# A change to a kernel

A Trainium2 kernel in raw Bass for eight cores. Each change is traced through the code before it is run; then its result is given, and at the end why.

## The inputs

From the reference program:

~~~python
kernel_name = 'mk_sandwich_d1_jaxref_2048_6850a5'
def setup_inputs(seed: int = 0):
    np.random.seed(seed)
    _w = jnp.asarray
    def _L0_attn_setup():
        import jax, jax.numpy as jnp
        import numpy as np
        HEADS = 16
        key = jax.random.key(seed)
        ks = jax.random.split(key, 5)
        B, T, D = (2, 2048, 2048)
        s = 0.02
        return {'x': jax.random.normal(ks[0], (B, T, D), dtype=jnp.float32), 'Wq': jax.random.normal(ks[1], (D, D), dtype=jnp.float32) * s, 'Wk': jax.random.normal(ks[2], (D, D), dtype=jnp.float32) * s, 'Wv': jax.random.normal(ks[3], (D, D), dtype=jnp.float32) * s, 'Wo': jax.random.normal(ks[4], (D, D), dtype=jnp.float32) * s}
    _L0_attn_in = _L0_attn_setup()
    def _L0_ffn_setup():
        import jax, jax.numpy as jnp
        import numpy as np
        D_MODEL = 2048
        D_EXPERT = 8192
        EPS = 1e-08
        def ternary_quant(w):
            scale = jnp.mean(jnp.abs(w)) + EPS
            q = jnp.clip(jnp.round(w / scale), -1.0, 1.0) * scale
            return w + jax.lax.stop_gradient(q - w)
        key = jax.random.key(seed)
        k_x, k_up, k_gate, k_down = jax.random.split(key, 4)
        std_in = 1.0 / np.sqrt(D_MODEL)
        std_exp = 1.0 / np.sqrt(D_EXPERT)
        return {'x': jax.random.normal(k_x, (4, 2048, D_MODEL), dtype=jnp.float32), 'W_up': jax.random.normal(k_up, (D_EXPERT, D_MODEL), dtype=jnp.float32) * std_in, 'W_gate': jax.random.normal(k_gate, (D_EXPERT, D_MODEL), dtype=jnp.float32) * std_in, 'W_down': jax.random.normal(k_down, (D_MODEL, D_EXPERT), dtype=jnp.float32) * std_exp}
    _L0_ffn_in = _L0_ffn_setup()
    _d = {
        "L0_attn_x": _L0_attn_in["x"],
        "L0_attn_Wq": _L0_attn_in["Wq"],
        "L0_attn_Wk": _L0_attn_in["Wk"],
        "L0_attn_Wv": _L0_attn_in["Wv"],
        "L0_attn_Wo": _L0_attn_in["Wo"],
        "L0_ffn_W_up": _L0_ffn_in["W_up"],
        "L0_ffn_W_gate": _L0_ffn_in["W_gate"],
        "L0_ffn_W_down": _L0_ffn_in["W_down"],
    }
    _x0 = _d["L0_attn_x"]
    _d["L0_attn_x"] = jax.random.normal(jax.random.fold_in(jax.random.key(seed), 1), (4, 2048, 2048), dtype=_x0.dtype)
    del _x0
    return _d
~~~

## The kernel

This version passes the check below. Parts that the changes do not touch are left out, as marked.

~~~python
import math
import numpy as np
import ml_dtypes
import concourse.bass as bass
import concourse.mybir as mybir
F32 = mybir.dt.float32
BF16 = mybir.dt.bfloat16
AF = mybir.ActivationFunctionType
ALU = mybir.AluOpType
AX = mybir.AxisListType
BF = ml_dtypes.bfloat16
class Par:
    def __init__(self, T=2048, D=2048, E=8192, B=4, NG=2, SUPER=8):
        self.T, self.D, self.E, self.B = T, D, E, B
        self.H = D // 128
        self.TT = T // 128
        self.QT = self.TT // 2
        self.TQ = T // 2
        self.DC = D // 128
        self.EC = E // 128
# ... lines 21 to 23 left out
        self.SUPER = min(SUPER, self.EC)
        assert self.EC % self.SUPER == 0
        self.NSUP = self.EC // self.SUPER
# ... lines 27 to 39 left out
def core_consts(par: Par, parity: int):
    TT, TQ = par.TT, par.TQ
# ... lines 42 to 50 left out
    for c in range(TT):
        if par.n_c[c] == 0:
            continue
        last = par.prefix(parity, c)[-1]
# ... lines 55 to 66 left out
    return dict(masks=masks.astype(BF), Gmat=G.astype(BF),
                counts=counts.astype(BF), Umat=U.astype(BF),
                ident=np.eye(128, dtype=np.float32))
def host_layouts(par, Wq, Wk, Wv, Wo, Wup, Wgate, Wdown):
    DC, EC, D = par.DC, par.EC, par.D
    def colmajor(Wm):
        a = Wm.reshape(DC, 128, DC, 128)
        return np.ascontiguousarray(a.transpose(2, 1, 0, 3)).reshape(DC, 128, D)
# ... lines 75 to 91 stand in the diff
    WkL = nc.dram_tensor("WkL", [DC, 128, D], F32, kind="ExternalInput").ap()
    WvR = nc.dram_tensor("WvR", [DC, 128, D], F32, kind="ExternalInput").ap()
    WoR = nc.dram_tensor("WoR", [DC, 128, D], F32, kind="ExternalInput").ap()
    UpL = nc.dram_tensor("UpL", [EC, 128, D], F32, kind="ExternalInput").ap()
    GateL = nc.dram_tensor("GateL", [EC, 128, D], F32, kind="ExternalInput").ap()
    DownR = nc.dram_tensor("DownR", [EC, 128, D], F32, kind="ExternalInput").ap()
    masks_in = nc.dram_tensor("masks", [TT, 128, 128], BF16, kind="ExternalInput").ap()
    G_in = nc.dram_tensor("Gmat", [TT, TQ], BF16, kind="ExternalInput").ap()
# ... lines 100 to 102 left out
    out_d = nc.dram_tensor("out", [TQ, D], F32, kind="ExternalOutput").ap()
    x1_spill = nc.dram_tensor("x1_spill", [TQ, D], F32, kind="Internal").ap()
    den_spill = nc.dram_tensor("den_spill", [H, TQ], F32, kind="Internal").ap()
    def at(handle, name, shape, dt, delta=0):
        addr = nc.lookup_mloc(handle).addr + delta
        return nc.alloc_sbuf_tensor_at(name, list(shape), dt, offset=addr).ap()
# ... lines 109 to 138 stand in the diff
    def sb(name, shape, dt=F32):
# ... lines 140 to 159 stand in the diff
    rstd = [sb(f"rstd{i}", (128, 1)) for i in range(3)]
    sc_misc = sb("sc_misc", (1, 8), F32)
    s_up = sb("s_up", (128, 8), F32)
    s_gate = sb("s_gate", (128, 8), F32)
    s_down = sb("s_down", (128, 8), F32)
    epsd = sb("epsd", (128, 1), F32)
    epsb = sb("epsb", (128, 1), F32)
    epsp = sb("epsp", (128, 1), F32)
    issq = sb("issq", (128, 1), F32)
    R01 = nc.alloc_psum_tensor("R01", [128, 2048], F32).ap()
    R23 = nc.alloc_psum_tensor("R23", [128, 2048], F32).ap()
    psS = [R01[:, 0:1024], R01[:, 1024:2048]]
    psOH, psDen = R23[:, 0:1024], R23[:, 1024:2048]
# ... lines 173 to 179 stand in the diff
    hq_Tv = hq_T.rearrange("p (c t) -> p c t", c=DC)
    h2_Tv = h2_T.rearrange("p (c t) -> p c t", c=DC)
    S = nc.alloc_semaphore
    c_in = S("c_in")
    c_v, c_a = S("c_v"), S("c_a")
    l1_x, l1_y = [S(f"l1_x{i}") for i in range(3)], [S(f"l1_y{i}") for i in range(3)]
    l1_st, l1_mv, l1_ln, l1_rs = S("l1_st"), S("l1_mv"), S("l1_ln"), S("l1_rs")
    l1_nm, l1_xn, l1_tr = S("l1_nm"), S("l1_xn"), S("l1_tr")
# ... lines 188 to 198 left out
    sv, sp = S("sv"), S("sp")
    wo_in = [S("wo_in0"), S("wo_in1")]
    wm, we = S("wm"), S("we")
    x2_x, x2_y = [S(f"x2_x{i}") for i in range(3)], [S(f"x2_y{i}") for i in range(3)]
    x2_s, x2_t = [S(f"x2_s{i}") for i in range(3)], [S(f"x2_t{i}") for i in range(3)]
    a_st, a_mv, a_ln, a_rs, a_nm, a_xn, a_x1 = [S("a_" + n) for n in ("st", "mv", "ln", "rs", "nm", "xn", "x1")]
    b_st, b_mv, b_ln, b_rs, b_nm, b_xn, b_tr = [S("b_" + n) for n in ("st", "mv", "ln", "rs", "nm", "xn", "tr")]
# ... lines 206 to 217 stand in the diff
        return 2 * nb + tb
    def pj_k(gi, hh, tb):
        return 2 * DC + 24 * gi + 4 * hh + tb
    def pj_v(gi, st):
# ... lines 222 to 227 stand in the diff
        ec, wi = divmod(i, 3)
        return wi, ec, absP[:, wi * 72 + ec:wi * 72 + ec + 1]
    def abs_q(nb):
        return [2 * nb, 2 * nb + 1]
    def abs_k(gi, hh):
# ... lines 233 to 236 left out
    with nc.Block() as blk:
        @blk.sync
        def _(sy):
            for i in range(NT1):
                if i >= 3:
                    sy.wait_ge(l1_tr, 4 * (i - 2))
                sy.dma_start(out=xt[i % 3][:, 0:hD], in_=x1_src(i)[:, 0:hD]).then_inc(l1_x[i % 3], 16)
            for i in range(NABS):
                wi, ec, _ = abs_of(i)
                if i < 2:
                    sy.wait_ge(l1_tr, 4 * (NT1 - 2 + i))
                else:
                    sy.wait_ge(ab_f[i % 2], i // 2)
                src = (UpL, GateL, DownR)[wi]
                sy.dma_start(out=xt[i % 2], in_=src[ec]).then_inc(ab_x[i % 2], 16)
            for h in range(H):
                sy.wait_ge(ds, 16 * (h + 1))
                if h >= 2:
                    sy.wait_ge(bc, h - 1)
                sy.dma_start(out=den_r[h % 2], in_=den_spill[h:h + 1, :]).then_inc(dr[h % 2], 16)
            def ld2(qk):
                if qk < 2:
                    sy.wait_ge(ab_f[qk], NABS // 2)
                elif qk == 2:
                    sy.wait_ge(wm, 4 * DC)
                else:
                    sy.wait_ge(b_tr, 4 * (qk - 2))
                sy.dma_start(out=xt[qk % 3][:, 0:hD],
                             in_=xq[qk * 128:(qk + 1) * 128, 0:hD]).then_inc(x2_x[qk % 3], 16)
            ld2(0)
            ld2(1)
# ... lines 268 to 304 stand in the diff
                        in_=masks_in.rearrange("c p n -> p c n")).then_inc(c_in, 16)
            g.dma_start(out=G_b[:, :], in_=G_in[:, :]).then_inc(c_in, 16)
            g.dma_start(out=counts_b[:, :], in_=counts_in[:, :]).then_inc(c_in, 16)
            g.dma_start(out=U_b.rearrange("p (c n) -> p c n", c=TT),
                        in_=U_in.rearrange("c p n -> p c n")).then_inc(c_in, 16)
            g.dma_start(out=ident_b[:, :], in_=ident_in[:, :]).then_inc(c_in, 16)
            for i in range(NT1):
                if i >= 3:
                    g.wait_ge(l1_tr, 4 * (i - 2))
                g.dma_start(out=xt[i % 3][:, hD:D], in_=x1_src(i)[:, hD:D]).then_inc(l1_y[i % 3], 16)
            def ld_w(src, pair):
                g.dma_start(out=wpair[pair][0], in_=src[:, 0:hD]).then_inc(w_in[pair], 16)
                g.dma_start(out=wpair[pair][1], in_=src[:, hD:D]).then_inc(w_in[pair], 16)
# ... lines 318 to 342 left out
            for db in range(4):
                for dc in range(DC):
                    j = db * DC + dc
                    if j >= 2:
                        g.wait_ge(wm, j - 1)
                    g.dma_start(out=wos[j % 2][:, 0:512],
                                in_=WoR[dc][:, db * 512:(db + 1) * 512]).then_inc(wo_in[j % 2], 16)
            def ld2(qk):
                if qk < 2:
                    g.wait_ge(ab_f[qk], NABS // 2)
                elif qk == 2:
                    g.wait_ge(wm, 4 * DC)
                else:
                    g.wait_ge(b_tr, 4 * (qk - 2))
                g.dma_start(out=xt[qk % 3][:, hD:D],
                            in_=xq[qk * 128:(qk + 1) * 128, hD:D]).then_inc(x2_y[qk % 3], 16)
            ld2(0)
            ld2(1)
# ... lines 361 to 405 stand in the diff
            v.memset(epsp[:, :], 1.0).then_inc(c_v, 1)
            for k, add in enumerate((D24, -1.0, -D24)):
                v.wait_ge(c_v, k + 1)
                v.tensor_single_scalar(epsp[:, :], epsp[:, :], add, ALU.add).then_inc(c_v, 1)
            for buf, val in ((ones128, 1.0), (onesrow, 1.0), (onescol, 1.0),
                             (epsb, 1e-5), (issq, float(T))):
                v.memset(buf[:, :], val).then_inc(c_v, 1)
            v.wait_ge(c_v, 8)
            v.tensor_single_scalar(epsb[:, :], epsb[:, :], 2.526212491824791e-13, ALU.add).then_inc(c_v, 1)
            def st1(i):
# ... lines 416 to 425 left out
                v.bn_aggr(mv[i % 3][:, :], stats[:, 0:24]).then_inc(l1_mv, 1)
# ... lines 427 to 491 left out
            def step(ins):
                nonlocal n_sv
                ins.then_inc(sv, 1)
                n_sv += 1
                v.wait_ge(sv, n_sv)
# ... lines 497 to 515 left out
            step(v.tensor_single_scalar(sc_misc[:, 0:3], sc_misc[:, 0:3], p.QEPS, ALU.add))
            v.wait_ge(sp, 2)
            for buf, col in ((s_up, 0), (s_gate, 1), (s_down, 2)):
                s_ps = psS[1][:, col:col + 1]
                for dst, mul in ((0, -1.0), (1, 0.5), (2, -0.5)):
                    step(v.tensor_single_scalar(buf[:, dst:dst + 1], s_ps, mul, ALU.mult))
                step(v.tensor_single_scalar(buf[:, 3:4], s_ps, epsp[:, 0:1], ALU.mult))
# ... lines 523 to 529 stand in the diff
                v.wait_ge(wm, DC * (db + 1))
                for qk in range(QT):
                    v.tensor_copy(attn_out[:, qk * D + db * 512:qk * D + (db + 1) * 512], bank[qk]).then_inc(we, 1)
            def ao(qk):
                return attn_out[:, qk * D:(qk + 1) * D]
            def st_a(qk):
# ... lines 536 to 539 left out
                v.wait_ge(we, 4 * QT)
                for c in range(4):
                    b = v.bn_stats(stats[:, c * 6:c * 6 + 6], ao(qk)[:, c * 512:(c + 1) * 512])
                b.then_inc(a_st, 1)
                v.wait_ge(a_st, qk + 1)
# ... lines 545 to 550 stand in the diff
                v.wait_ge(a_rs, qk + 1)
                v.wait_ge(a_mv, qk + 1)
                if qk >= 3:
                    v.wait_ge(b_xn, qk - 2)
                v.tensor_scalar(nmr[r][:, :], mv[r][:, 0:1], -1.0, rstd[r][:, 0:1],
                                ALU.mult, ALU.mult).then_inc(a_nm, 1)
# ... lines 557 to 559 left out
                v.tensor_add(xt[r], xt[r], ao(qk)).then_inc(a_x1, 1)
# ... lines 561 to 563 left out
                v.wait_ge(a_mv, min(qk + 2, QT))
# ... lines 565 to 568 left out
                v.bn_aggr(mv[r][:, :], stats[:, 0:24]).then_inc(b_mv, 1)
                v.wait_ge(b_rs, qk + 1)
                v.wait_ge(b_mv, qk + 1)
                v.tensor_scalar(nmr[r][:, :], mv[r][:, 0:1], -1.0, rstd[r][:, 0:1],
                                ALU.mult, ALU.mult).then_inc(b_nm, 1)
                for grp in (0, 2):
# ... lines 575 to 643 stand in the diff
                v.wait_ge(f_rs, qk + 1)
                v.wait_ge(f_mv, qk + 1)
                if qk >= 3:
                    v.wait_ge(f_xn, qk - 2)
                v.tensor_scalar(nmr[r][:, :], mv[r][:, 0:1], -1.0, rstd[r][:, 0:1],
# ... lines 649 to 658 stand in the diff
            s.activation(issq[:, :], issq[:, :], AF.Ln).then_inc(c_a, 1)
            s.wait_ge(c_a, 1)
            s.activation(issq[:, :], issq[:, :], AF.Exp, scale=-0.5).then_inc(c_a, 1)
            def rs1(i):
                r = rstd[i % 3]
# ... lines 664 to 666 left out
                s.activation(r[:, :], mv[i % 3][:, 1:2], AF.Ln, bias=epsb[:, 0:1]).then_inc(l1_ln, 1)
                s.wait_ge(l1_ln, i + 1)
                s.activation(r[:, :], r[:, :], AF.Exp, scale=-0.5).then_inc(l1_rs, 1)
            s.wait_ge(c_v, 10)
            rs1(0)
            for i in range(NT1):
                s.wait_ge(l1_nm, i + 1)
                s.wait_ge(l1_rs, i + 1)
                s.activation(xt[i % 3], xt[i % 3], AF.Identity, bias=nmr[i % 3][:, 0:1],
                             scale=rstd[i % 3][:, 0:1]).then_inc(l1_xn, 1)
# ... lines 677 to 684 left out
            def absum(tiles):
                for i in tiles:
                    wi, ec, col = abs_of(i)
                    if wi == 2:
                        s.wait_ge(ab_x[i % 2], 16 * (i // 2 + 1))
                        s.activation(xt[i % 2], xt[i % 2], AF.Abs, accum_out=col).then_inc(ab_f[i % 2], 1)
            for nb in range(DC):
                absum(abs_q(nb))
            for gi in range(NGRP):
                for hh in range(NG):
                    absum(abs_k(gi, hh))
                for hh in range(NG):
                    h = gi * NG + hh
                    for c in range(TT):
# ... lines 699 to 703 left out
                        s.activation(strip[c % 2][:, 0:cols], psS[c % 2][:, 0:cols], AF.Exp).then_inc(sx, 1)
# ... lines 705 to 708 left out
                    s.activation(den_f[:, :], den_f[:, :], AF.Exp, scale=-1.0).then_inc(di, 1)
            def rs(n, of_mv, of_ln, of_rs, rot, bias):
                s.wait_ge(of_mv, n + 1)
                s.activation(rstd[rot][:, :], mv[rot][:, 1:2], AF.Ln, bias=bias).then_inc(of_ln, 1)
                s.wait_ge(of_ln, n + 1)
# ... lines 714 to 719 stand in the diff
                s.wait_ge(a_nm, qk + 1)
                s.wait_ge(a_rs, qk + 1)
                s.activation(ao(qk), ao(qk), AF.Identity, bias=nmr[r][:, 0:1],
                             scale=rstd[r][:, 0:1]).then_inc(a_xn, 1)
                if qk + 1 < QT:
# ... lines 725 to 731 left out
                s.wait_ge(x2_t[r], 16 * (qk // 3 + 1))
                s.activation(xt[r], xt[r], AF.Identity, bias=nmr[r][:, 0:1],
                             scale=rstd[r][:, 0:1]).then_inc(b_xn, 1)
                for grp in (1, 3):
# ... lines 736 to 774 stand in the diff
                        s.wait_ge(f_nm, qk - 1)
                    rs(qk + 1, f_mv, f_ln, f_rs, (qk + 1) % 3, epsd[:, 0:1])
        @blk.tensor
        def _(t):
            t.wait_ge(c_in, 80)
            for i in range(NT1):
                t.wait_ge(l1_xn, i + 1)
                for grp in range(4):
                    half = grp % 2
                    used = 2 * i + grp // 2
                    if used:
                        t.wait_ge(l1_ev[half], used)
                    for j in range(4):
                        dc = grp * 4 + j
                        ins = t.transpose(psTr[half][:, j * 128:(j + 1) * 128],
                                          xt[i % 3][:, dc * 128:(dc + 1) * 128], ident_b[:, :])
                    ins.then_inc(l1_tr, 1)
# ... lines 792 to 794 left out
            def proj(n, rhs, tb, pair):
                if n >= 8:
                    t.wait_ge(ev, n - 7)
                for dc in range(DC):
                    wsl = wpair[pair][dc // 8]
                    ins = t.matmul(bank[n % 8], wsl[:, (dc % 8) * 128:(dc % 8 + 1) * 128],
# ... lines 801 to 807 left out
            for gi in range(NGRP):
# ... lines 809 to 817 left out
                for st in range(TT):
                    n = pj_v(gi, st)
                    t.wait_ge(ev, n - 7)
                    for dc in range(DC):
                        ins = t.matmul(bank[n % 8][:, 0:gw], h_Tv[:, dc, st * 128:(st + 1) * 128],
# ... lines 823 to 826 left out
                for c in range(TT):
                    ins = t.matmul(psDen[0:TT, 0:gw], U_b[:, c * TT:(c + 1) * TT],
# ... lines 829 to 831 left out
                for hh in range(NG):
# ... lines 833 to 846 left out
                    for c in range(TT):
# ... lines 848 to 857 left out
                        for qb in range((cols + 511) // 512):
                            wdt = min(512, cols - qb * 512)
                            ins = t.matmul(psDen[:, qb * 512:qb * 512 + wdt], ones128[:, :],
# ... lines 861 to 864 left out
                        for qb in range((cols + 511) // 512):
                            wdt = min(512, cols - qb * 512)
                            ins = t.matmul(psOH[:, qb * 512:qb * 512 + wdt],
# ... lines 868 to 871 left out
                    for qb in range(2):
                        ins = t.matmul(psOH[:, qb * 512:(qb + 1) * 512],
# ... lines 874 to 879 left out
            for h in range(H):
# ... lines 881 to 883 left out
                for qb in range(2):
                    ins = t.matmul((psDen, psOH)[h % 2][:, qb * 512:(qb + 1) * 512], onesrow[0:1, :],
# ... lines 886 to 891 left out
            t.matmul(psS[0][0:1, 0:6], onescol[:, :], ap6, start=True, stop=True,
                     skip_group_check=True).then_inc(sp, 1)
            t.wait_ge(sv, 18)
            t.matmul(psS[1][:, 0:3], onesrow[0:1, :], sc_misc[0:1, 0:3], start=True, stop=True,
                     skip_group_check=True).then_inc(sp, 1)
            t.wait_ge(om, H)
            t.wait_ge(sv, 42)
            for db in range(4):
                for dc in range(DC):
                    j = db * DC + dc
                    t.wait_ge(wo_in[j % 2], 16 * (j // 2 + 1))
                    for qk in range(QT):
                        if dc == 0 and db > 0:
                            t.wait_ge(we, QT * (db - 1) + qk + 1)
                        ins = t.matmul(bank[qk], outheads[:, dc * TQ + qk * 128:dc * TQ + (qk + 1) * 128],
                                       wos[j % 2][:, 0:512], start=(dc == 0), stop=(dc == DC - 1),
                                       skip_group_check=True)
                    ins.then_inc(wm, 1)
            t.wait_ge(we, 4 * QT)
            for qk in range(QT):
                t.wait_ge(b_xn, qk + 1)
                for grp in range(4):
                    half = grp % 2
                    used = 2 * qk + grp // 2
                    if used:
                        t.wait_ge(b_ev[half], used)
                    for j in range(4):
                        dc = grp * 4 + j
                        ins = t.transpose(psTr[half][:, j * 128:(j + 1) * 128],
                                          xt[qk % 3][:, dc * 128:(dc + 1) * 128], ident_b[:, :])
# ... lines 922 to 955 stand in the diff
    WqL, WkL, WvR, WoR, UpL, GateL, DownR = lay
    consts = [core_consts(par, parity) for parity in (0, 1)]
    in_maps, perms = [], []
    for core in range(2 * par.B):
        b, parity = core // 2, core % 2
        own = par.owned[parity]
        perm = np.concatenate([np.arange(g * 128, (g + 1) * 128) for g in own])
        perms.append(perm)
        cc = consts[parity]
        in_maps.append(dict(
            xs=x[b], xq=np.ascontiguousarray(x[b][perm]),
            WqL=WqL, WkL=WkL, WvR=WvR, WoR=WoR,
            UpL=UpL, GateL=GateL, DownR=DownR,
# ... lines 969 to 990 left out
~~~

## The check

Each version is built for the chip and then run in the instruction-level simulator with its race detector on. The run must end, and the outputs must be finite and agree with the reference within bounds. A version can fail by a data race, a semaphore race, a deadlock, NaN or inf, wrong values, a read of memory that it has not written, or a refusal by the build. The simulator fills memory that was never written with NaN and refuses most reads of bytes that still belong to an earlier tile. The race detector takes semaphore waits and drains, with what follows from them, as order. Queue order serves between TensorE's matmuls and transposes, except in the row-tile case below; on another engine it does not order a compute instruction's write after an earlier compute instruction's read, whatever the distance. It also counts as data races, when nothing orders them, two engines on one PSUM bank and 32-partition quadrant, reads included; two matmuls from different row tiles of one tiling mode into one bank and quadrant; and two Pool instructions in which different Q7 cores both read or both write the same 16 partitions, the cores being counted from each operand's start partition. A wait on an engine's compute instruction covers its earlier compute instructions. Most reads of SBUF or PSUM bytes last written under another tensor's name are refused, padding included.

## Change 1, to the kernel above

~~~diff
--- before.py
+++ after.py
@@ -75,17 +75,22 @@
     def up_tiles(Wm):
         a = Wm.reshape(EC, 128, DC, 128)
         return np.ascontiguousarray(a.transpose(0, 3, 2, 1)).reshape(EC, 128, D)
+    def down_slabs(Wm):
+        a = np.ascontiguousarray(Wm.T).reshape(EC // 4, 4, 128, 4, D // 4)
+        return np.ascontiguousarray(a.transpose(3, 0, 2, 1, 4)).reshape(EC, 128, D)
     return (colmajor(Wq), colmajor(Wk),
             np.ascontiguousarray(Wv.reshape(DC, 128, D)),
             np.ascontiguousarray(Wo.reshape(DC, 128, D)),
             up_tiles(Wup), up_tiles(Wgate),
-            np.ascontiguousarray(np.ascontiguousarray(Wdown.T).reshape(EC, 128, D)))
+            down_slabs(Wdown))
 def build_program(p: Par):
     nc = bass.Bass("TRN2", target_bir_lowering=False)
     D, T, TQ, TT, QT, DC, EC = p.D, p.T, p.TQ, p.TT, p.QT, p.DC, p.EC
     H, NG, NGRP, SUPER, NSUP = p.H, p.NG, p.NGRP, p.SUPER, p.NSUP
     hD = D // 2
     gw = NG * 128
+    NGR = EC // 2
+    LASTG, LASTQ = 3, 8
     xs = nc.dram_tensor("xs", [T, D], F32, kind="ExternalInput").ap()
     xq = nc.dram_tensor("xq", [TQ, D], F32, kind="ExternalInput").ap()
     WqL = nc.dram_tensor("WqL", [DC, 128, D], F32, kind="ExternalInput").ap()
@@ -109,30 +114,28 @@
     arena_a_h = nc.alloc_sbuf_tensor("arena_a", [128, DC * T], BF16)
     h_T = arena_a_h.ap()
     attn_out = at(arena_a_h, "attn_out", (128, QT * D), F32)
-    down_acc = at(arena_a_h, "down_acc", (128, QT * D), F32)
-    arena_b = nc.alloc_sbuf_tensor("arena_b", [128, DC * TQ], BF16).ap()
-    hq_T = outheads = ternDown = arena_b
-    arena_c = nc.alloc_sbuf_tensor("arena_c", [128, H * TQ], BF16).ap()
-    Qb = h2_T = arena_c
+    x1f = [at(arena_a_h, f"x1f{i}", (128, D), F32, delta=4 * i * D) for i in range(QT)]
+    arena_bc_h = nc.alloc_sbuf_tensor("arena_bc", [128, DC * TQ + H * TQ], BF16)
+    arena_bc = arena_bc_h.ap()
+    hq_T = outheads = arena_bc[:, 0:DC * TQ]
+    Qb = h2_T = arena_bc[:, DC * TQ:DC * TQ + H * TQ]
+    fs_ = [at(arena_bc_h, f"fs{i}", (128, hD), F32, delta=4 * i * hD) for i in range(4)]
+    fsUp, fsGt = fs_[0:2], fs_[2:4]
+    tt_ = [at(arena_bc_h, f"tt{i}", (128, D), BF16, delta=16 * hD + 2 * i * D) for i in range(4)]
+    tUp, tGt = tt_[0:2], tt_[2:4]
+    down_out = at(arena_bc_h, "down_out", (128, QT * 3 * 512), F32, delta=16 * hD)
+    fsDn = [fsUp[0], fsGt[0], fsUp[1], fsGt[1]]
     o1, o2, o3 = NG * T, NG * T + TT * gw, NG * T + TT * gw + DC * gw
     d_attn = o3 + 2 * TQ + TT * 128
-    d_ffn = SUPER * TQ + 4 * D
-    arena_d_h = nc.alloc_sbuf_tensor("arena_d", [128, max(d_attn, d_ffn, 8192)], BF16)
+    arena_d_h = nc.alloc_sbuf_tensor("arena_d", [128, d_attn], BF16)
     arena_d = arena_d_h.ap()
     Kg, Vg, wvg = arena_d[:, 0:o1], arena_d[:, o1:o2], arena_d[:, o2:o3]
     bc_sb = at(arena_d_h, "bc_sb", (128, TQ), F32, delta=2 * o3)
     den_f = at(arena_d_h, "den_f", (1, TQ), F32, delta=2 * o3)
     masks_b = arena_d[:, o3 + 2 * TQ:o3 + 2 * TQ + TT * 128]
-    s0 = SUPER * TQ
-    hidden = arena_d[:, 0:s0]
-    tUp = [arena_d[:, s0 + i * D:s0 + (i + 1) * D] for i in (0, 1)]
-    tGt = [arena_d[:, s0 + i * D:s0 + (i + 1) * D] for i in (2, 3)]
     arena_x_h = nc.alloc_sbuf_tensor("arena_x", [128, 3 * D], F32)
     arena_x = arena_x_h.ap()
     xt = [arena_x[:, i * D:(i + 1) * D] for i in range(3)]
-    fsUp = [arena_x[:, i * hD:(i + 1) * hD] for i in (0, 1)]
-    fsGt = [arena_x[:, i * hD:(i + 1) * hD] for i in (2, 3)]
-    fsDn = [arena_x[:, i * hD:(i + 1) * hD] for i in (4, 5)]
     wqk = [at(arena_x_h, f"wqk{i}", (128, hD), BF16, delta=(8 + i) * D) for i in range(4)]
     wpair = [(wqk[0], wqk[1]), (wqk[2], wqk[3])]
     wos = [at(arena_x_h, f"wos{i}", (128, D), BF16, delta=(8 + 2 * i) * D) for i in (0, 1)]
@@ -140,20 +143,29 @@
         return nc.alloc_sbuf_tensor(name, list(shape), dt).ap()
     strip = [sb("stripA", (128, QT * 128), BF16), sb("stripB", (128, QT * 128), BF16)]
     silu_t = sb("silu_t", (128, TQ), BF16)
-    den_r = [sb("den_fA", (1, TQ)), sb("den_fB", (1, TQ))]
-    counts_b = sb("counts_b", (1, TQ), BF16)
+    den_h = nc.alloc_sbuf_tensor("den_fAB", [128, 2 * TQ], F32)
+    den_r = [den_h.ap()[0:1, 0:TQ], den_h.ap()[0:1, TQ:2 * TQ]]
+    counts_h = nc.alloc_sbuf_tensor("counts_b", [128, TQ], BF16)
+    counts_b = counts_h.ap()[0:1, :]
     G_b_h = nc.alloc_sbuf_tensor("G_b", [TT, TQ], BF16)
     G_b = G_b_h.ap()
     qmC = at(G_b_h, "qmC", (128, hD), BF16)
     qm_sign = [strip[0], qmC]
-    qm_down = strip[1]
+    hid = [at(arena_a_h, f"hidA{i}", (128, TQ), BF16, delta=2 * i * TQ) for i in range(32)] + \
+          [at(arena_d_h, f"hidD{i}", (128, TQ), BF16, delta=2 * i * TQ) for i in range(16)] + \
+          [at(arena_x_h, f"hidX{i}", (128, TQ), BF16, delta=2 * i * TQ) for i in range(12)] + \
+          [at(den_h, f"hidN{i}", (128, TQ), BF16, delta=2 * i * TQ) for i in range(4)]
+    tdn = [strip[1], counts_h.ap(), sb("tdn2", (128, TQ), BF16), silu_t]
+    tdl = [at(arena_d_h, f"tdl{i}", (128, TQ), BF16, delta=2 * i * TQ) for i in range(LASTQ)]
     U_b = sb("U_b", (128, TT * TT), BF16)
     ident_b = sb("ident_b", (128, 128), F32)
     ones128 = sb("ones128", (128, 128), BF16)
     onesrow = sb("onesrow", (1, 128), F32)
     onescol = sb("onescol", (128, 1), F32)
     vsufT = sb("vsufT", (TT, gw), BF16)
-    absP = sb("absP", (128, 3 * 72), F32)
+    absP_h = nc.alloc_sbuf_tensor("absP", [128, 3 * 72], F32)
+    absP = absP_h.ap()
+    fstats = at(absP_h, "fstats", (128, 24 * QT), F32)
     stats = sb("stats", (128, 24), F32)
     mv = [sb(f"mv{i}", (128, 2)) for i in range(3)]
     nmr = [sb(f"nmr{i}", (128, 1)) for i in range(3)]
@@ -173,7 +185,7 @@
     psTr = [R01[:, 0:512], R23[:, 0:512]]
     bank = [R01[:, i * 512:(i + 1) * 512] for i in range(4)] + \
            [R23[:, i * 512:(i + 1) * 512] for i in range(4)]
-    psDown = [R01, R23]
+    bankD = [bank[i] for i in (0, 1, 4, 5, 2, 3, 6, 7)]
     psUp = [psS[0], psS[1]]
     psGt = [psOH, psDen]
     h_Tv = h_T.rearrange("p (c t) -> p c t", c=DC)
@@ -206,12 +218,12 @@
     b_ev = [S("b_ev0"), S("b_ev1")]
     fu_x = [S("fu_x0"), S("fu_x1")]
     fg_x = [S("fg_x0"), S("fg_x1")]
-    fd_x = [S("fd_x0"), S("fd_x1")]
-    sg, ta, tl, tq, td = S("sg"), S("ta"), S("tl"), S("tq"), S("td")
-    uu, gg, si, hd, dm, ac = S("uu"), S("gg"), S("si"), S("hd"), S("dm"), S("ac")
-    f_x, f_y = [S(f"f_x{i}") for i in range(3)], [S(f"f_y{i}") for i in range(3)]
+    fd_x = [S(f"fd_x{i}") for i in range(4)]
+    sg, ta, dg, td = S("sg"), S("ta"), S("dg"), S("td")
+    uu, gg, si, hd, dmg, dmt, ac = S("uu"), S("gg"), S("si"), S("hd"), S("dmg"), S("dmt"), S("ac")
+    f_x = [S(f"f_x{i}") for i in range(QT)]
     f_st, f_mv, f_ln, f_rs, f_nm, f_xn, f_ad = [S("f_" + n) for n in ("st", "mv", "ln", "rs", "nm", "xn", "ad")]
-    f_s, f_t = [S(f"f_s{i}") for i in range(3)], [S(f"f_t{i}") for i in range(3)]
+    f_s, f_t = S("f_s"), S("f_t")
     NT1 = TT + QT
     NABS = 3 * EC
     def pj_q(nb, tb):
@@ -222,6 +234,21 @@
         return 2 * DC + 24 * gi + 8 + st
     def w_count(load):
         return 32 * (load // 2 + 1)
+    def last(db):
+        return LASTQ if db == 3 else LASTG
+    def down_at(n):
+        db, gr = divmod(n, NGR)
+        if db == 3 and gr >= NGR - LASTQ:
+            return db, gr, tdl[gr - (NGR - LASTQ)]
+        return db, gr, tdn[n % 4]
+    def down_read(n):
+        db, gr = divmod(n, NGR)
+        if gr < NGR - last(db):
+            return dmg, db * (NGR - LASTG) + gr + 1
+        return dmt, QT * (db + 1)
+    def down_src(n):
+        db, gr = divmod(n, NGR)
+        return DownR[db * (EC // 4) + gr // 2][:, (gr % 2) * hD:(gr % 2 + 1) * hD]
     def x1_src(i):
         return xs[i * 128:(i + 1) * 128, :] if i < TT else xq[(i - TT) * 128:(i - TT + 1) * 128, :]
     def abs_of(i):
@@ -268,37 +295,37 @@
             for qk in range(QT):
                 if qk + 2 < QT:
                     ld2(qk + 2)
+                if qk == 1:
+                    sy.wait_ge(wm, 4 * DC)
+                    for half in (0, 1):
+                        sy.dma_start(out=fsUp[half], in_=UpL[0][:, half * hD:(half + 1) * hD]).then_inc(fu_x[half], 16)
                 sy.wait_ge(a_x1, qk + 1)
                 sy.dma_start(out=x1_spill[qk * 128:(qk + 1) * 128, 0:hD],
                              in_=xt[qk % 3][:, 0:hD]).then_inc(x2_s[qk % 3], 16)
-            for ec in range(EC):
+            for ec in range(1, EC):
                 for half in (0, 1):
-                    if ec == 0:
-                        sy.wait_ge(b_tr, 4 * 7)
-                    else:
-                        sy.wait_ge(sg, 4 * (ec - 1) + half + 1)
+                    sy.wait_ge(sg, 4 * (ec - 1) + half + 1)
                     sy.dma_start(out=fsUp[half], in_=UpL[ec][:, half * hD:(half + 1) * hD]).then_inc(fu_x[half], 16)
-            def ld3(qk):
-                if qk == 0:
-                    sy.wait_ge(sg, 4 * EC)
-                elif qk == 2:
-                    sy.wait_ge(tq, 2 * EC)
-                elif qk >= 3:
-                    sy.wait_ge(f_s[qk % 3], 16 * (qk // 3))
-                sy.dma_start(out=xt[qk % 3][:, 0:hD],
-                             in_=x1_spill[qk * 128:(qk + 1) * 128, 0:hD]).then_inc(f_x[qk % 3], 16)
             for i in range(3):
                 sy.wait_ge(x2_s[i], 16 * len(range(i, QT, 3)))
-            ld3(0)
-            ld3(1)
+                sy.wait_ge(x2_t[i], 16 * len(range(i, QT, 3)))
+            for n in range(0, 4 * NGR, 2):
+                if n < 4:
+                    sy.wait_ge(sg, 4 * (EC - 1) + n // 2 + 1)
+                else:
+                    sy.wait_ge(dg, n - 3)
+                sy.dma_start(out=fsDn[n % 4], in_=down_src(n)).then_inc(fd_x[n % 4], 16)
+                qk = (n - 3 * NGR - 4) // 2
+                if 0 <= qk < QT:
+                    sy.wait_ge(dmg, 3 * (NGR - LASTG) + 2 * qk + 2)
+                    sy.dma_start(out=x1f[qk][:, 0:hD],
+                                 in_=x1_spill[qk * 128:(qk + 1) * 128, 0:hD]).then_inc(f_x[qk], 16)
+                    sy.dma_start(out=x1f[qk][:, hD:D],
+                                 in_=x1_spill[qk * 128:(qk + 1) * 128, hD:D]).then_inc(f_x[qk], 16)
             for qk in range(QT):
-                if qk + 2 < QT:
-                    ld3(qk + 2)
                 sy.wait_ge(f_ad, qk + 1)
-                sy.dma_start(out=out_d[qk * 128:(qk + 1) * 128, 0:hD],
-                             in_=xt[qk % 3][:, 0:hD]).then_inc(f_s[qk % 3], 16)
-            for i in range(3):
-                sy.wait_ge(f_s[i], 16 * len(range(i, QT, 3)))
+                sy.dma_start(out=out_d[qk * 128:(qk + 1) * 128, 0:hD], in_=x1f[qk][:, 0:hD]).then_inc(f_s, 16)
+            sy.wait_ge(f_s, 16 * QT)
         @blk.gpsimd
         def _(g):
             g.dma_start(out=masks_b.rearrange("p (c n) -> p c n", c=TT),
@@ -361,45 +388,27 @@
             for qk in range(QT):
                 if qk + 2 < QT:
                     ld2(qk + 2)
+                if qk == 1:
+                    g.wait_ge(wm, 4 * DC)
+                    for half in (0, 1):
+                        g.dma_start(out=fsGt[half], in_=GateL[0][:, half * hD:(half + 1) * hD]).then_inc(fg_x[half], 16)
                 g.wait_ge(a_x1, qk + 1)
                 g.dma_start(out=x1_spill[qk * 128:(qk + 1) * 128, hD:D],
                             in_=xt[qk % 3][:, hD:D]).then_inc(x2_t[qk % 3], 16)
-            def ld_gate(ec):
+            for ec in range(1, EC):
                 for half in (0, 1):
-                    if ec == 0:
-                        g.wait_ge(b_tr, 4 * 8)
-                    else:
-                        g.wait_ge(sg, 4 * (ec - 1) + 2 + half + 1)
+                    g.wait_ge(sg, 4 * (ec - 1) + 2 + half + 1)
                     g.dma_start(out=fsGt[half], in_=GateL[ec][:, half * hD:(half + 1) * hD]).then_inc(fg_x[half], 16)
-            def ld_down(ec):
-                for half in (0, 1):
-                    if ec > 0:
-                        g.wait_ge(tq, 2 * (ec - 1) + half + 1)
-                    g.dma_start(out=fsDn[half], in_=DownR[ec][:, half * hD:(half + 1) * hD]).then_inc(fd_x[half], 16)
-            for ec in range(EC):
-                ld_gate(ec)
-                ld_down(ec)
-            def ld3(qk):
-                if qk == 0:
-                    g.wait_ge(sg, 4 * EC)
-                elif qk == 2:
-                    g.wait_ge(tq, 2 * EC)
-                elif qk >= 3:
-                    g.wait_ge(f_t[qk % 3], 16 * (qk // 3))
-                g.dma_start(out=xt[qk % 3][:, hD:D],
-                            in_=x1_spill[qk * 128:(qk + 1) * 128, hD:D]).then_inc(f_y[qk % 3], 16)
-            for i in range(3):
-                g.wait_ge(x2_t[i], 16 * len(range(i, QT, 3)))
-            ld3(0)
-            ld3(1)
+            for n in range(1, 4 * NGR, 2):
+                if n < 4:
+                    g.wait_ge(sg, 4 * (EC - 1) + 2 + n // 2 + 1)
+                else:
+                    g.wait_ge(dg, n - 3)
+                g.dma_start(out=fsDn[n % 4], in_=down_src(n)).then_inc(fd_x[n % 4], 16)
             for qk in range(QT):
-                if qk + 2 < QT:
-                    ld3(qk + 2)
                 g.wait_ge(f_ad, qk + 1)
-                g.dma_start(out=out_d[qk * 128:(qk + 1) * 128, hD:D],
-                            in_=xt[qk % 3][:, hD:D]).then_inc(f_t[qk % 3], 16)
-            for i in range(3):
-                g.wait_ge(f_t[i], 16 * len(range(i, QT, 3)))
+                g.dma_start(out=out_d[qk * 128:(qk + 1) * 128, hD:D], in_=x1f[qk][:, hD:D]).then_inc(f_t, 16)
+            g.wait_ge(f_t, 16 * QT)
         @blk.vector
         def _(v):
             D24 = float(1.5 * 2.0 ** -24)
@@ -523,7 +532,7 @@
                 step(v.tensor_single_scalar(buf[:, 4:5], buf[:, 3:4], -1.0, ALU.mult))
                 step(v.tensor_tensor(buf[:, 6:7], buf[:, 1:2], buf[:, 3:4], ALU.add))
                 step(v.tensor_single_scalar(buf[:, 5:6], buf[:, 6:7], -1.0, ALU.mult))
-            step(v.tensor_tensor(epsd[:, :], s_down[:, 0:1], s_down[:, 0:1], ALU.mult))
+            step(v.tensor_tensor(epsd[:, :], s_down[:, 1:2], s_down[:, 1:2], ALU.mult))
             step(v.reciprocal(epsd[:, :], epsd[:, :]))
             step(v.tensor_tensor(epsd[:, :], epsd[:, :], epsb[:, :], ALU.mult))
             for db in range(4):
@@ -545,6 +554,11 @@
                 if qk >= 3:
                     v.wait_ge(b_ln, qk - 2)
                 v.bn_aggr(mv[qk % 3][:, :], stats[:, 0:24]).then_inc(a_mv, 1)
+            def add_signs(ec):
+                for s, dst in enumerate((tUp[ec % 2][:, 0:hD], tUp[ec % 2][:, hD:D],
+                                         tGt[ec % 2][:, 0:hD], tGt[ec % 2][:, hD:D])):
+                    v.wait_ge(sg, 4 * ec + s + 1)
+                    v.tensor_add(dst, dst, qm_sign[s % 2][:, 0:hD]).then_inc(ta, 1)
             st_a(0)
             for qk in range(QT):
                 r = qk % 3
@@ -575,69 +589,48 @@
                     v.wait_ge(b_tr, 4 * qk + grp + 1)
                     v.tensor_copy(h2_Tv[:, grp * 4:grp * 4 + 4, qk * 128:(qk + 1) * 128],
                                   psTr[0].rearrange("p (j t) -> p j t", j=4)).then_inc(b_ev[0], 1)
-            def add_signs(ec):
-                for s, dst in enumerate((tUp[ec % 2][:, 0:hD], tUp[ec % 2][:, hD:D],
-                                         tGt[ec % 2][:, 0:hD], tGt[ec % 2][:, hD:D])):
-                    v.wait_ge(sg, 4 * ec + s + 1)
-                    v.tensor_add(dst, dst, qm_sign[s % 2][:, 0:hD]).then_inc(ta, 1)
-            def quant_down(ec):
-                sup, ecl = divmod(ec, SUPER)
-                for half in (0, 1):
-                    k = 2 * ec + half
-                    dst = ternDown[:, ecl * D + half * hD:ecl * D + (half + 1) * hD]
-                    qm = qm_down[:, 0:hD]
-                    v.wait_ge(fd_x[half], 16 * (ec + 1))
-                    if sup > 0:
-                        v.wait_ge(dm, 8 * sup)
-                    v.tensor_scalar(dst, fsDn[half], s_down[:, 1:2], s_down[:, 4:5],
-                                    ALU.add, ALU.is_lt).then_inc(tl, 1)
-                    if k > 0:
-                        v.wait_ge(td, k)
-                    v.tensor_scalar(qm, fsDn[half], s_down[:, 1:2], s_down[:, 3:4],
-                                    ALU.subtract, ALU.is_gt).then_inc(tq, 1)
-                    v.wait_ge(tl, k + 1)
-                    v.wait_ge(tq, k + 1)
-                    v.tensor_tensor(dst, qm, dst, ALU.subtract).then_inc(td, 1)
-            add_signs(0)
-            quant_down(0)
-            for sup in range(NSUP):
-                for ecl in range(SUPER):
-                    ec = sup * SUPER + ecl
-                    if ec + 1 < EC and (ec + 1) % SUPER != 0:
-                        add_signs(ec + 1)
-                        quant_down(ec + 1)
-                    v.wait_ge(gg, 2 * (ec + 1))
-                    v.wait_ge(si, ec + 1)
-                    if sup > 0:
-                        v.wait_ge(dm, 8 * sup)
-                    v.scalar_tensor_tensor(hidden[:, ecl * TQ:(ecl + 1) * TQ], psGt[ec % 2],
-                                           s_gate[:, 1:2], silu_t[:, 0:TQ],
-                                           ALU.mult, ALU.mult).then_inc(hd, 1)
-                if sup + 1 < NSUP:
-                    add_signs((sup + 1) * SUPER)
-                for tki in range(QT):
-                    v.wait_ge(dm, 8 * sup + tki + 1)
-                    dst = down_acc[:, tki * D:(tki + 1) * D]
-                    if sup == 0:
-                        v.tensor_copy(dst, psDown[tki % 2]).then_inc(ac, 1)
-                    else:
-                        v.wait_ge(ac, 8 * (sup - 1) + tki + 1)
-                        v.tensor_add(dst, dst, psDown[tki % 2]).then_inc(ac, 1)
-                if sup + 1 < NSUP:
-                    quant_down((sup + 1) * SUPER)
-            def da(qk):
-                return down_acc[:, qk * D:(qk + 1) * D]
+                if qk == QT - 3:
+                    add_signs(0)
+            def add_down(n):
+                _, _, dst = down_at(n)
+                v.wait_ge(dg, n + 1)
+                v.tensor_add(dst, dst, qm_sign[n % 2][:, 0:hD]).then_inc(td, 1)
+            for ec in range(EC):
+                if ec + 1 < EC:
+                    add_signs(ec + 1)
+                else:
+                    for n in range(3):
+                        add_down(n)
+                v.wait_ge(gg, 2 * (ec + 1))
+                v.wait_ge(si, ec + 1)
+                v.scalar_tensor_tensor(hid[ec], psGt[ec % 2], s_gate[:, 1:2], silu_t[:, 0:TQ],
+                                       ALU.mult, ALU.mult).then_inc(hd, 1)
+            def dout(db, qk):
+                return down_out[:, (qk * 3 + db) * 512:(qk * 3 + db + 1) * 512]
+            def fst(db, qk):
+                return fstats[:, qk * 24 + db * 6:qk * 24 + db * 6 + 6]
+            for db in range(4):
+                for gr in range(NGR):
+                    n = db * NGR + gr
+                    if n >= 3 and not (db > 0 and gr == 0):
+                        add_down(n)
+                    if db > 0 and 2 <= gr < 2 + QT:
+                        qk = gr - 2
+                        if qk == 0:
+                            v.wait_ge(ac, QT * db)
+                        v.bn_stats(fst(db - 1, qk), dout(db - 1, qk)).then_inc(f_st, 1)
+                if db < 3:
+                    add_down((db + 1) * NGR)
+                    for qk in range(QT):
+                        v.wait_ge(dmt, QT * db + qk + 1)
+                        v.tensor_copy(dout(db, qk), bankD[qk]).then_inc(ac, 1)
             def st_f(qk):
-                v.wait_ge(ac, 8 * (NSUP - 1) + qk + 1)
-                if qk > 0:
-                    v.wait_ge(f_mv, qk)
-                for c in range(4):
-                    b = v.bn_stats(stats[:, c * 6:c * 6 + 6], da(qk)[:, c * 512:(c + 1) * 512])
-                b.then_inc(f_st, 1)
-                v.wait_ge(f_st, qk + 1)
+                v.wait_ge(dmt, QT * 3 + qk + 1)
+                v.bn_stats(fst(3, qk), bankD[qk]).then_inc(f_st, 1)
+                v.wait_ge(f_st, QT * 3 + qk + 1)
                 if qk >= 3:
                     v.wait_ge(f_ln, qk - 2)
-                v.bn_aggr(mv[qk % 3][:, :], stats[:, 0:24]).then_inc(f_mv, 1)
+                v.bn_aggr(mv[qk % 3][:, :], fstats[:, qk * 24:qk * 24 + 24]).then_inc(f_mv, 1)
             st_f(0)
             for qk in range(QT):
                 r = qk % 3
@@ -649,10 +642,10 @@
                                 ALU.mult, ALU.mult).then_inc(f_nm, 1)
                 if qk + 1 < QT:
                     st_f(qk + 1)
-                v.wait_ge(f_x[r], 16 * (qk // 3 + 1))
-                v.wait_ge(f_y[r], 16 * (qk // 3 + 1))
+                v.wait_ge(f_x[qk], 32)
                 v.wait_ge(f_xn, qk + 1)
-                v.tensor_add(xt[r], xt[r], da(qk)).then_inc(f_ad, 1)
+                v.tensor_add(x1f[qk][:, 0:1536], x1f[qk][:, 0:1536], down_out[:, qk * 1536:(qk + 1) * 1536])
+                v.tensor_add(x1f[qk][:, 1536:D], x1f[qk][:, 1536:D], bankD[qk]).then_inc(f_ad, 1)
         @blk.scalar
         def _(s):
             s.wait_ge(c_v, 9)
@@ -714,6 +707,18 @@
                 s.activation(rstd[rot][:, :], rstd[rot][:, :], AF.Exp, scale=-0.5).then_inc(of_rs, 1)
             def ao(qk):
                 return attn_out[:, qk * D:(qk + 1) * D]
+            def signs(ec):
+                for k, (fs, x_in, sc, tern) in enumerate((
+                        (fsUp[0], fu_x[0], s_up, tUp[ec % 2][:, 0:hD]), (fsUp[1], fu_x[1], s_up, tUp[ec % 2][:, hD:D]),
+                        (fsGt[0], fg_x[0], s_gate, tGt[ec % 2][:, 0:hD]), (fsGt[1], fg_x[1], s_gate, tGt[ec % 2][:, hD:D]))):
+                    n = 4 * ec + k
+                    s.wait_ge(x_in, 16 * (ec + 1))
+                    if ec >= 2:
+                        s.wait_ge(gg, 2 * (ec - 1))
+                    s.activation(tern, fs, AF.Sign, bias=sc[:, 5:6])
+                    if n >= 2:
+                        s.wait_ge(ta, n - 1)
+                    s.activation(qm_sign[k % 2][:, 0:hD], fs, AF.Sign, bias=sc[:, 6:7]).then_inc(sg, 1)
             rs(0, a_mv, a_ln, a_rs, 0, epsb[:, 0:1])
             for qk in range(QT):
                 r = qk % 3
@@ -736,39 +741,43 @@
                     s.wait_ge(b_tr, 4 * qk + grp + 1)
                     s.activation(h2_Tv[:, grp * 4:grp * 4 + 4, qk * 128:(qk + 1) * 128],
                                  psTr[1].rearrange("p (j t) -> p j t", j=4), AF.Identity).then_inc(b_ev[1], 1)
-            def signs(ec):
-                for k, (fs, x_in, sc, tern) in enumerate((
-                        (fsUp[0], fu_x[0], s_up, tUp[ec % 2][:, 0:hD]), (fsUp[1], fu_x[1], s_up, tUp[ec % 2][:, hD:D]),
-                        (fsGt[0], fg_x[0], s_gate, tGt[ec % 2][:, 0:hD]), (fsGt[1], fg_x[1], s_gate, tGt[ec % 2][:, hD:D]))):
-                    n = 4 * ec + k
-                    s.wait_ge(x_in, 16 * (ec + 1))
-                    if ec >= 2:
-                        s.wait_ge(gg, 2 * (ec - 1))
-                    s.activation(tern, fs, AF.Sign, bias=sc[:, 5:6])
-                    if n >= 2:
-                        s.wait_ge(ta, n - 1)
-                    s.activation(qm_sign[k % 2][:, 0:hD], fs, AF.Sign, bias=sc[:, 6:7]).then_inc(sg, 1)
-            s.wait_ge(sv, 42)
-            signs(0)
-            for sup in range(NSUP):
-                for ecl in range(SUPER):
-                    ec = sup * SUPER + ecl
-                    if ec + 1 < EC and (ec + 1) % SUPER != 0:
-                        signs(ec + 1)
-                    s.wait_ge(uu, 2 * (ec + 1))
-                    if ec > 0:
-                        s.wait_ge(hd, ec)
-                    s.activation(silu_t[:, 0:TQ], psUp[ec % 2], AF.Silu, scale=s_up[:, 1:2]).then_inc(si, 1)
-                if sup + 1 < NSUP:
-                    signs((sup + 1) * SUPER)
-            def da(qk):
-                return down_acc[:, qk * D:(qk + 1) * D]
+                if qk == QT - 3:
+                    signs(0)
+            def signs_down(n):
+                _, _, dst = down_at(n)
+                s.wait_ge(fd_x[n % 4], 16 * (n // 4 + 1))
+                if n == 3:
+                    s.wait_ge(hd, EC)
+                elif 4 <= n < 4 * NGR - LASTQ:
+                    s.wait_ge(*down_read(n - 4))
+                if n == 4 * NGR - LASTQ:
+                    s.wait_ge(dmg, 3 * (NGR - LASTG) + NGR - LASTQ)
+                s.activation(dst, fsDn[n % 4], AF.Sign, bias=s_down[:, 5:6])
+                if n >= 2:
+                    s.wait_ge(td, n - 1)
+                else:
+                    s.wait_ge(ta, 4 * EC - 1 + n)
+                s.activation(qm_sign[n % 2][:, 0:hD], fsDn[n % 4], AF.Sign, bias=s_down[:, 6:7]).then_inc(dg, 1)
+            for ec in range(EC):
+                if ec + 1 < EC:
+                    signs(ec + 1)
+                else:
+                    for n in range(3):
+                        signs_down(n)
+                s.wait_ge(uu, 2 * (ec + 1))
+                if ec > 0:
+                    s.wait_ge(hd, ec)
+                s.activation(silu_t[:, 0:TQ], psUp[ec % 2], AF.Silu, scale=s_up[:, 1:2]).then_inc(si, 1)
+            for n in range(3, 4 * NGR):
+                signs_down(n)
             rs(0, f_mv, f_ln, f_rs, 0, epsd[:, 0:1])
             for qk in range(QT):
                 r = qk % 3
                 s.wait_ge(f_nm, qk + 1)
                 s.wait_ge(f_rs, qk + 1)
-                s.activation(da(qk), da(qk), AF.Identity, bias=nmr[r][:, 0:1],
+                da = down_out[:, qk * 1536:(qk + 1) * 1536]
+                s.activation(da, da, AF.Identity, bias=nmr[r][:, 0:1], scale=rstd[r][:, 0:1])
+                s.activation(bankD[qk], bankD[qk], AF.Identity, bias=nmr[r][:, 0:1],
                              scale=rstd[r][:, 0:1]).then_inc(f_xn, 1)
                 if qk + 1 < QT:
                     if qk + 1 >= 3:
@@ -922,34 +931,42 @@
                     ins.then_inc(b_tr, 1)
             t.wait_ge(b_ev[0], 2 * QT)
             t.wait_ge(b_ev[1], 2 * QT)
-            for sup in range(NSUP):
-                for ecl in range(SUPER):
-                    ec = sup * SUPER + ecl
-                    t.wait_ge(ta, 4 * (ec + 1))
-                    if ecl == 0 and sup > 0:
-                        t.wait_ge(ac, 8 * sup)
-                    if ecl >= 2:
-                        t.wait_ge(si, ec - 1)
-                        t.wait_ge(hd, ec - 1)
-                    for th in range(2):
-                        for w_t, reg, done in ((tUp[ec % 2], psUp[ec % 2], uu), (tGt[ec % 2], psGt[ec % 2], gg)):
-                            for dc in range(DC):
-                                ins = t.matmul(reg[:, th * 512:(th + 1) * 512], w_t[:, dc * 128:(dc + 1) * 128],
-                                               h2_Tv[:, dc, th * 512:(th + 1) * 512],
-                                               start=(dc == 0), stop=(dc == DC - 1), skip_group_check=True)
-                            ins.then_inc(done, 1)
-                t.wait_ge(hd, SUPER * (sup + 1))
-                t.wait_ge(td, 2 * SUPER * (sup + 1))
-                for tki in range(QT):
-                    if tki >= 2:
-                        t.wait_ge(ac, 8 * sup + tki - 1)
-                    for ecl in range(SUPER):
-                        for db in range(4):
-                            ins = t.matmul(psDown[tki % 2][:, db * 512:(db + 1) * 512],
-                                           hidden[:, ecl * TQ + tki * 128:ecl * TQ + (tki + 1) * 128],
-                                           ternDown[:, ecl * D + db * 512:ecl * D + (db + 1) * 512],
-                                           start=(ecl == 0), stop=(ecl == SUPER - 1), skip_group_check=True)
-                    ins.then_inc(dm, 1)
+            for ec in range(EC):
+                t.wait_ge(ta, 4 * (ec + 1))
+                if ec >= 2:
+                    t.wait_ge(si, ec - 1)
+                    t.wait_ge(hd, ec - 1)
+                for th in range(2):
+                    for w_t, reg, done in ((tUp[ec % 2], psUp[ec % 2], uu), (tGt[ec % 2], psGt[ec % 2], gg)):
+                        for dc in range(DC):
+                            ins = t.matmul(reg[:, th * 512:(th + 1) * 512], w_t[:, dc * 128:(dc + 1) * 128],
+                                           h2_Tv[:, dc, th * 512:(th + 1) * 512],
+                                           start=(dc == 0), stop=(dc == DC - 1), skip_group_check=True)
+                        ins.then_inc(done, 1)
+            def down(n, qk, e):
+                db, gr, tern = down_at(n)
+                return t.matmul(bankD[qk], hid[2 * gr + e][:, qk * 128:(qk + 1) * 128],
+                                tern[:, e * 512:(e + 1) * 512], start=(gr == 0 and e == 0),
+                                stop=(gr == NGR - 1 and e == 1), skip_group_check=True)
+            t.wait_ge(hd, EC - 1)
+            for db in range(4):
+                end = NGR - last(db)
+                for gr in range(end):
+                    t.wait_ge(td, db * NGR + gr + 1)
+                    for qk in range(QT):
+                        if gr == 0 and db > 0:
+                            t.wait_ge(ac, QT * (db - 1) + qk + 1)
+                        elif gr == 0 and qk == 4:
+                            t.wait_ge(hd, EC)
+                        for e in range(2):
+                            ins = down(db * NGR + gr, qk, e)
+                    ins.then_inc(dmg, 1)
+                t.wait_ge(td, (db + 1) * NGR)
+                for qk in range(QT):
+                    for gr in range(end, NGR):
+                        for e in range(2):
+                            ins = down(db * NGR + gr, qk, e)
+                    ins.then_inc(dmt, 1)
     return nc
 def make_in_maps(par, x, Wq, Wk, Wv, Wo, Wup, Wgate, Wdown):
     lay = host_layouts(par, Wq, Wk, Wv, Wo, Wup, Wgate, Wdown)
~~~

### Trace

Step 1. The hunks, in order.
- Host: `down_slabs` reorders W_down. `NGR`=32, `LASTG`=3, `LASTQ`=8.
- Arenas: `x1f` over `arena_a`. `arena_b` and `arena_c` merge into `arena_bc`, which carries `fs_`, `tt_` and `down_out`. `arena_d` is now sized by `d_attn` alone.
- Small buffers: `den_h` and `counts_h` are widened; `hid` (64 tiles), `tdn`, `tdl` and `fstats` over `absP` are new.
- PSUM: `bankD` replaces `psDown`, order 0,1,4,5,2,3,6,7.
- Semaphores: `dg`, `dmg`, `dmt`, four `fd_x`, eight `f_x`, single `f_s` and `f_t`. Helpers `down_at`, `down_read`, `down_src`.
- Sync and gpsimd queues: early loads of ec=0, a 128-trip down stream, `x1f` loads, new stores.
- Vector: `epsd` from column 1, `add_signs(0)` at qk=5, `add_down`, copies, statistics, final adds.
- Scalar: `signs(0)` at qk=5, `signs_down`, final normalisation partly in PSUM.
- Tensor: 64 up/gate trips, then four column blocks of down.

Step 2. Space. Large parts: 65536 + 65536 + 32768 + 24576 = 188416 B. Strips 4096, silu 2048, den 8192, counts 2048, G_b 2048 and tdn2 2048 give 208896. U_b 512, ident 512, ones128 256, onesrow 512, onescol 4 and vsufT 512 give 211204. absP 864, stats 96, mv 24, nmr 12, rstd 12, sc_misc 32, the s_ buffers 96 and the four [128,1] buffers 16 give 212356. Rounding each to 32 B gives about 212736. The Trainium skill puts the usable space at about 208 KiB, 212992 B. It fits, narrowly.

Step 3. Overlay extents. `fs_` covers 0..16384 of `arena_bc`, `tt_` 16384..32768, `h2_T` 32768..65536. `down_out` is 8·3·512·4 = 49152 from 16384, ending at 65536. `hid` tiles are 2048 B each: 32 fill `arena_a`, 16 `arena_d`, 12 `arena_x`, 4 `den_h`. `fstats` takes 768 of 864 B. Nothing runs past its arena.

Step 4. Weight layout. `down_slabs` gives DownR[db·16+a][p, b·512+c] = W.T[(4a+b)·128+p, db·512+c]. `down_src` reads slab gr//2, half gr%2, so b = 2(gr%2)+e and the row block is 4(gr//2)+2(gr%2)+e = 2gr+e. The matmul uses `hid[2 * gr + e]`, which agrees. `absum` still covers each element once.

Step 5. Scale. The new ternary is a sum of two signs, hence -2, 0 or 2. True output is 0.5·s times raw, so the variance epsilon must be divided by (0.5s)²; `s_down[:, 1:2]` is 0.5s. Biases 5 and 6 are the same thresholds the up weights use.

Step 6. Early loads: can `fsUp` overwrite `outheads` while it is read? `sy.wait_ge(wm, 4 * DC)` is 64, after the last output-projection matmul; gpsimd has the same wait. `signs(0)` writes `tUp[0]` after the scalar engine's `b_tr` wait, which follows those matmuls.

Step 7. The removed `s.wait_ge(sv, 42)`: does scalar read `s_up` too soon? It has waited on `a_nm`, a vector instruction later than the `sv` steps, which covers them.

Step 8. Deadlock at qk=5? Scalar finishes its evacuations for qk=5, then blocks at k=2 on `ta` 1. Vector finishes grp 2, then `add_signs(0)` waits `sg` 1. Neither needs qk=6. Sync issued the loads at qk=1, after `ld2(3)` on `b_tr` 4. Progress holds.

Step 9. Up/gate loop. Tensor ec=2 waits `si` 1 and `hd` 1, so the banks of ec=0 are free. Scalar `signs(2)` waits `gg` 2, so `tUp[0]` has been read. At ec=63, `signs_down(0)` waits `ta` 255 and n=1 waits 256: both qm buffers are free. n=2 waits `td` 1, supplied by `add_down(0)` before vector's wait on `gg` 128. No cycle.

Step 10. Old owners under `hid`. hid[0] overwrites `attn_out`; vector's reads of it precede its waits on `b_mv`, and `gg` comes after the whole transpose phase. hid[48] falls on `xt`: the spill DMA must have read it. The `x2_t` wait is printed; the `x2_s` wait would stand in left-out lines. The in-place scalar write of `xt` already depends on both spills, and the change does not touch it.

Step 11. PSUM turnover. `t.wait_ge(hd, EC - 1)` frees banks 0,1,4,5 (ec=62); qk 0..3 use exactly these. At qk=4 `hd` 64 frees 2,3,6,7. Silu of ec=63 reads banks 2,3 meanwhile. Each group starts once per bank at gr=0, e=0, and owns all 512 columns.

Step 12. Ternary slots. n=3 is `silu_t`, behind `hd` 64. n=4 waits `dmg` 1. n=32 waits down_read(28) = `dmg` 29; n=33 waits down_read(29) = `dmt` 8. The tail needs only `td` 32, so n=33 does not hold it up. n=120 waits `dmg` 87+24=111; `tdl` lies on hid 32..39, read by gr 16..19, already done. n=120..127 use eight separate slots.

Step 13. Down DMA slots. n=0 waits `sg` 253, n=1 255, n=2 254, n=3 256, each the last reader of its buffer. n≥4 waits `dg` n-3, the sign pair on n-4; the increment sits on the second activation, covering the first. Each `fd_x` has one DMA in flight.

Step 14. `x1f` loads. n=100 gives qk=0, waiting `dmg` 89, i.e. db=3, gr 0 and 1, which read hid 0..3, the bytes of x1f[0]. n=114 gives qk=7, `dmg` 103, hid up to 31. Each wait needs groups only up to n-3, whose slabs are already issued. The spill is covered by waits on both `x2_s` and `x2_t`.

Step 15. Evacuation. Vector does `add_down((db+1)*32)` (needs `dg` 33 at db=0, obtainable from `dmg` 29), then copies on `dmt`. Next-block matmuls wait `ac` per bank. `down_out` overwrites `tUp` and `h2_T` only after `dmt` 1, past every up/gate matmul. The statistics wait `ac` 8·db.

Step 16. Final phase. `f_st` reaches 24, then 24+qk+1 gates `bn_aggr` over 24 values. Scalar writes `bankD[qk]` after `f_nm`, later than vector's read of that bank, while vector works on bank qk+1. Vector rereads after `f_xn`; its add has one PSUM input. PSUM writes are fp32. `f_x` 32 and the totals of 128 on `f_s` and `f_t` are full counts. A wait on `f_ad` covers the first add too.

Step 17. Weighing. No fault was met. The riskiest new access is the `tdl` write over live `hid` tiles, closed by `s.wait_ge(dmg, 3 * (NGR - LASTG) + NGR - LASTQ)`. The residual doubt is the narrow space total. The forecast is a pass.

Verdict before the run: it passes the check (chance of passing: 87 in 100).

### Result

The version passed the check. It also gave the right result on a Trainium2 chip.

## Why change 1 passed

A near version deadlocked:

~~~text
DeadlockException: Deadlock detected!
simulate(): machine quiescent with 5 timeline(s) still parked — deadlock:
  Core 0: ACT waits for SP, SP waits for DVE, DVE waits for ACT.
  Core 0: ACT is stuck at I-6634 (EventSemaphore, just before kernel.py:715): fu_x0 (Sem178) is 0 and must be >= 16. SP I-654 (DMACopy, kernel.py:307) would add 16, but comes 5 instructions after I-649, where SP is stuck; 63 more instructions would add to it.
  Core 0: SP is stuck at I-649 (EventSemaphore, just before kernel.py:299): a_x1 (Sem168) is 6 and must be >= 7. DVE I-4074 (TensorTensor, kernel.py:567) would add 1, but comes 1 instruction after I-4073, where DVE is stuck; 1 more instruction would add to it.
[cut]
~~~

From that version to this one:

~~~diff
--- before.py
+++ after.py
@@ -296,13 +296,14 @@
                 if qk + 2 < QT:
                     ld2(qk + 2)
+                if qk == 1:
+                    sy.wait_ge(wm, 4 * DC)
+                    for half in (0, 1):
+                        sy.dma_start(out=fsUp[half], in_=UpL[0][:, half * hD:(half + 1) * hD]).then_inc(fu_x[half], 16)
                 sy.wait_ge(a_x1, qk + 1)
                 sy.dma_start(out=x1_spill[qk * 128:(qk + 1) * 128, 0:hD],
                              in_=xt[qk % 3][:, 0:hD]).then_inc(x2_s[qk % 3], 16)
-            for ec in range(EC):
+            for ec in range(1, EC):
                 for half in (0, 1):
-                    if ec == 0:
-                        sy.wait_ge(wm, 4 * DC)
-                    else:
-                        sy.wait_ge(sg, 4 * (ec - 1) + half + 1)
+                    sy.wait_ge(sg, 4 * (ec - 1) + half + 1)
                     sy.dma_start(out=fsUp[half], in_=UpL[ec][:, half * hD:(half + 1) * hD]).then_inc(fu_x[half], 16)
             for i in range(3):
@@ -388,13 +389,14 @@
                 if qk + 2 < QT:
                     ld2(qk + 2)
+                if qk == 1:
+                    g.wait_ge(wm, 4 * DC)
+                    for half in (0, 1):
+                        g.dma_start(out=fsGt[half], in_=GateL[0][:, half * hD:(half + 1) * hD]).then_inc(fg_x[half], 16)
                 g.wait_ge(a_x1, qk + 1)
                 g.dma_start(out=x1_spill[qk * 128:(qk + 1) * 128, hD:D],
                             in_=xt[qk % 3][:, hD:D]).then_inc(x2_t[qk % 3], 16)
-            for ec in range(EC):
+            for ec in range(1, EC):
                 for half in (0, 1):
-                    if ec == 0:
-                        g.wait_ge(wm, 4 * DC)
-                    else:
-                        g.wait_ge(sg, 4 * (ec - 1) + 2 + half + 1)
+                    g.wait_ge(sg, 4 * (ec - 1) + 2 + half + 1)
                     g.dma_start(out=fsGt[half], in_=GateL[ec][:, half * hD:(half + 1) * hD]).then_inc(fg_x[half], 16)
             for n in range(1, 4 * NGR, 2):
@@ -553,4 +555,9 @@
                     v.wait_ge(b_ln, qk - 2)
                 v.bn_aggr(mv[qk % 3][:, :], stats[:, 0:24]).then_inc(a_mv, 1)
+            def add_signs(ec):
+                for s, dst in enumerate((tUp[ec % 2][:, 0:hD], tUp[ec % 2][:, hD:D],
+                                         tGt[ec % 2][:, 0:hD], tGt[ec % 2][:, hD:D])):
+                    v.wait_ge(sg, 4 * ec + s + 1)
+                    v.tensor_add(dst, dst, qm_sign[s % 2][:, 0:hD]).then_inc(ta, 1)
             st_a(0)
             for qk in range(QT):
@@ -583,14 +590,10 @@
                     v.tensor_copy(h2_Tv[:, grp * 4:grp * 4 + 4, qk * 128:(qk + 1) * 128],
                                   psTr[0].rearrange("p (j t) -> p j t", j=4)).then_inc(b_ev[0], 1)
-            def add_signs(ec):
-                for s, dst in enumerate((tUp[ec % 2][:, 0:hD], tUp[ec % 2][:, hD:D],
-                                         tGt[ec % 2][:, 0:hD], tGt[ec % 2][:, hD:D])):
-                    v.wait_ge(sg, 4 * ec + s + 1)
-                    v.tensor_add(dst, dst, qm_sign[s % 2][:, 0:hD]).then_inc(ta, 1)
+                if qk == QT - 3:
+                    add_signs(0)
             def add_down(n):
                 _, _, dst = down_at(n)
                 v.wait_ge(dg, n + 1)
                 v.tensor_add(dst, dst, qm_sign[n % 2][:, 0:hD]).then_inc(td, 1)
-            add_signs(0)
             for ec in range(EC):
                 if ec + 1 < EC:
~~~

The easiest place to break was the early weight preparation at `if qk == QT - 3:`. There the scalar engine runs `signs(0)` with two of its x1 iterations, qk 6 and 7, still to come.

The near version shows the cost. ACT stood at `fu_x0`, which was 0 and needed 16. SP's load of `UpL[0]` (I-654) came after the whole spill loop, and SP was stuck at `a_x1` 6, needing 7. The addition for qk=6 that would raise it (I-4074) sat one instruction beyond DVE's stuck I-4073, and the message says DVE waited for ACT. That wait is likely on ACT's `a_xn` for qk=6; its line is left out.

The passing version issues both loads under `if qk == 1:`. `wm` 64 is already met there, because `ld2(2)` waited for it. These loads on SP and the Pool queue then need nothing from qk=6.

The vector half matters too. `signs(0)` at k=2 waits `ta` 1. With `add_signs(0)` after the loop, DVE would reach qk=6 first and wait for ACT: a second cycle, not run. Placing `add_signs(0)` at `qk == QT - 3` closes it. The rule comes from the code and the message: each queue runs in program order, so a wait must not depend on something queued behind it.

The trace in hindsight. Step 8 decided it: it paired `signs(0)` with `add_signs(0)` at qk=5, and it placed the loads at qk=1, which breaks the cycle that the near version met. The byte total in step 2 recounts to 212356, and to 212736 after rounding, narrowly under about 208 KiB; the build's acceptance settles that doubt. Step 10 rested on left-out lines for the `x2_s` wait and for the scalar write's dependence on both spills. The clean race check supports it without showing the lines. Step 8 treated the gate loads only through step 6's remark on gpsimd, though `fg_x` needs the same placement.

To carry over. When work for the next phase is moved into a loop on one engine, check that the DMA queues and the engine that answers its semaphores reach their matching lines without needing a later trip of that loop.
